# A change to a kernel

A Trainium2 kernel in raw Bass. Each change is traced through the code before it is run; then its result is given, and at the end why.

## The inputs

The reference program's inputs, by name, type and shape:

~~~text
x: float32 [1354, 128]
adj: int32 [1354, 1354]
L0_gnn_W: float32 [128, 128]
L0_gnn_a: float32 [256, 1]
L0_ffn_Wg: float32 [128, 8]
L0_ffn_bg: float32 [8]
L0_ffn_bias: float32 [8]
L0_ffn_W1: float32 [8, 128, 256]
L0_ffn_b1: float32 [8, 256]
L0_ffn_W2: float32 [8, 256, 128]
L0_ffn_b2: float32 [8, 128]
L1_gnn_W0: float32 [128, 128]
L1_gnn_W1: float32 [128, 128]
L1_gnn_a1: float32 [256, 1]
L1_gnn_W2: float32 [128, 128]
L1_gnn_a2: float32 [256, 1]
L1_gnn_W3: float32 [128, 128]
L1_gnn_a3: float32 [256, 1]
L1_ffn_router_w1: float32 [128, 64]
L1_ffn_router_b1: float32 [64]
L1_ffn_router_w2: float32 [64, 6]
L1_ffn_router_b2: float32 [6]
L1_ffn_expert_w1: float32 [6, 128, 128]
L1_ffn_expert_b1: float32 [6, 128]
L1_ffn_expert_w2: float32 [6, 128, 128]
L1_ffn_expert_b2: float32 [6, 128]
L1_ffn_expert_w3: float32 [6, 128, 128]
L1_ffn_expert_b3: float32 [6, 128]
L2_gnn_W: float32 [128, 128]
L2_gnn_a: float32 [64, 1]
L2_gnn_gamma: float32 [128]
L2_gnn_beta: float32 [128]
L2_ffn_weight: float32 [128, 128]
L2_ffn_bias: float32 [128]
L3_gnn_W: float32 [128, 128]
L3_gnn_a: float32 [256, 1]
L3_ffn_gate_w: float32 [128, 16]
L3_ffn_gate_b: float32 [16]
L3_ffn_w1: float32 [16, 128, 256]
L3_ffn_w2: float32 [16, 128, 256]
L3_ffn_w3: float32 [16, 256, 128]
~~~

## The kernel

This version passes the check below. Parts that the changes do not touch are left out, as marked.

~~~python
from contextlib import ExitStack
import concourse.bass as bass
from concourse import mybir
F32 = mybir.dt.float32
F32R = mybir.dt.float32r
BF16 = mybir.dt.bfloat16
I32 = mybir.dt.int32
U32 = mybir.dt.uint32
ALU = mybir.AluOpType
ACT = mybir.ActivationFunctionType
AX_X = mybir.AxisListType.X
P = 128
D = 128
LN_EPS = 1e-5
BANK = 512
AW = D + 2
SLOTS = 3
GATS = [("G0", 0.2), ("G1a", 0.01), ("G1b", 0.01), ("G1c", 0.01), ("G2", None), ("G3", 0.2)]
# ... lines 19 to 25 stand in the diff
    NT = -(-N // P)
    NP = NT * P
    LAST = N - (NT - 1) * P
    CHUNKS = [(c, min(BANK, NP - c)) for c in range(0, NP, BANK)]
    NCH = len(CHUNKS)
    GROUPS = [(b, b * SLOTS, min(SLOTS, NT - b * SLOTS)) for b in range(-(-NT // SLOTS))]
    NG = len(GROUPS)
    TPB = BANK // P
    assert NT % 2 == 1 and LAST < P
    EXPERTS_BEFORE = [sum(e for e, _ in MOES[:f]) for f in range(len(MOES))]
    with ExitStack() as ctx:
        def sb(name, shape, dt=F32):
            return ctx.enter_context(nc.sbuf_tensor(name, shape, dt))
        def sem(name):
            return ctx.enter_context(nc.semaphore(name))
        x = sb("x", [P, NT, D])
        xn = sb("xn", [P, NT, D])
        inT = sb("inT", [P, NP])
        maskT = sb("maskT", [P, NT, NP], BF16)
        mask_nat = [sb(f"mask_nat{b}", [P, NP], BF16) for b in range(2)]
# ... lines 46 to 57 left out
        w_ext = sb("w_ext", [P, len(GATS), D + 1])
        a_row = [[sb(f"a_row{g}_{h}", [P, D]) for h in range(2)] for g in range(len(GATS))]
        wa = sb("wa", [P, len(GATS), 2])
        wa_rep = [[sb(f"wa_rep{g}_{h}", [P, P]) for h in range(2)] for g in range(len(GATS))]
        dot_junk = sb("dot_junk", [P, D])
        w0 = sb("w0", [P, D])
        wh = sb("wh", [P, NT, AW])
# ... lines 65 to 68 left out
        f1_pos = sb("f1_pos", [P, NP])
        low = [sb(f"low{b}", [P, NP]) for b in range(2)]
        prob = [sb(f"prob{b}", [P, NP]) for b in range(2)]
        adj_i = [buf[:, 0:N].bitcast(I32) for buf in low]
        count_junk = f1_pos[:, 0:NP // 2].bitcast(BF16)[:, 0:N]
        inv_sum = sb("inv_sum", [P, NT])
        hp = sb("hp", [P, NT, D])
        hp_exp = sb("hp_exp", [P, NT, D])
        gate_w = [sb("gate_w0", [P, 8]), sb("gate_w1", [64, 6]), sb("gate_w2", [P, 16])]
        gate_b = [sb(f"gate_b{f}", [P, e]) for f, (e, _) in enumerate(MOES)]
# ... lines 79 to 81 left out
        router_h = sb("router_h", [64, NP])
# ... lines 83 to 87 left out
        top_at_f = sb("top_at_f", [P, NT, 8])
        top_w = sb("top_w", [P, NT, 4])
        disp = sb("disp", [P, NT, 16])
        disp_2 = sb("disp_2", [P, NT, 16])
# ... lines 92 to 107 stand in the diff
        gamma = sb("gamma", [P, D])
        beta = sb("beta", [P, D])
        ps = ctx.enter_context(nc.psum_tensor("ps", [P, 8, BANK], F32))
        TILE_BANKS, ROW_BANKS, MISC = 0, 4, 7
        def tiles_in(bank, n, width):
            return ps[:, bank, 0:n * width].rearrange("p (s w) -> p s w", w=width)
        def row_bank(c):
            return ps[:, ROW_BANKS + c, 0:CHUNKS[c][1]]
        def tile_out(t):
            return ps[:, t // TPB, (t % TPB) * P:(t % TPB + 1) * P]
        def cols(t):
            return slice(t * P, (t + 1) * P)
        x_in = sem("x_in")
# ... lines 121 to 126 stand in the diff
        dve_done = sem("dve_done")
        act_done = sem("act_done")
        pad_cleared = sem("pad_cleared")
        adj_used = sem("adj_used")
# ... lines 131 to 133 left out
        mask_copied = sem("mask_copied")
# ... lines 135 to 138 left out
        rows_made = sem("rows_made")
        inT_made = sem("inT_made")
# ... lines 141 to 150 left out
        prob_made = sem("prob_made")
        prob_used = sem("prob_used")
        att_made = sem("att_made")
# ... lines 154 to 162 left out
        disp_turned = sem("disp_turned")
        dispT_made = sem("dispT_made")
        bias_made = sem("bias_made")
        bias_added = sem("bias_added")
# ... lines 167 to 178 stand in the diff
        y_made = sem("y_made")
        y_used = sem("y_used")
        expert_used = sem("expert_used")
        lin_made = sem("lin_made")
        INPUTS = {name: i for i, name in enumerate(
            ["G0", "F0", "G1n", "G1a", "G1b", "G1c", "F1", "G2", "F2", "G3", "F3"])}
        TOKENS = {name: i for i, name in enumerate(
            ["G0", "F0", "G1n", "G1b", "G1c", "F1", "G2", "F2", "G3", "F3"])}
# ... lines 187 to 189 left out
        def row(name, lo, hi):
            ap = io[name]
            flat = ap.rearrange("a b -> (a b)") if len(ap.shape) == 2 else ap
            return flat[lo:hi].rearrange("(o n) -> o n", o=1).to_broadcast([P, hi - lo])
        param_loads = []
        for g, (w, a) in enumerate(GAT_PARAMS):
            param_loads.append((w_ext[:, g, 0:D], io[w]))
            if a:
                param_loads.append((a_row[g][0][:], row(a, 0, D)))
                param_loads.append((a_row[g][1][:], row(a, D, 2 * D)))
        param_loads += [
            (w0[:], io["L1_gnn_W0"]),
            (gate_w[0][:], io["L0_ffn_Wg"]), (gate_w[1][:], io["L1_ffn_router_w2"]),
            (gate_w[2][:], io["L3_ffn_gate_w"]),
            (gate_b[0][:], row("L0_ffn_bg", 0, 8)), (gate_b_more[:], row("L0_ffn_bias", 0, 8)),
            (gate_b[1][:], row("L1_ffn_router_b2", 0, 6)), (gate_b[2][:], row("L3_ffn_gate_b", 0, 16)),
            (router_w1[:], io["L1_ffn_router_w1"]),
            (router_b1[:], io["L1_ffn_router_b1"].rearrange("(p o) -> p o", o=1)),
            (bias_out[0][:], io["L0_ffn_b2"]), (bias_out[1][:], io["L1_ffn_expert_b3"]),
            (lin_wT[:], io["L2_ffn_weight"]), (lin_b[:], row("L2_ffn_bias", 0, D)),
            (gamma[:], row("L2_gnn_gamma", 0, D)), (beta[:], row("L2_gnn_beta", 0, D)),
        ]
# ... lines 212 to 233 stand in the diff
            sp.dma_start(x[:, 0:NT - 1, :], io["x"][0:(NT - 1) * P, :].rearrange("(t p) d -> p t d", p=P)).then_inc(x_in, 16)
            sp.wait_ge(pad_cleared, 1)
            sp.dma_start(x[0:LAST, NT - 1, :], io["x"][(NT - 1) * P:N, :]).then_inc(x_in, 16)
            for t in range(NT):
                rows = P if t < NT - 1 else LAST
                if t >= 2:
                    sp.wait_ge(adj_used, t - 1)
                if t == NT - 1:
# ... lines 242 to 256 stand in the diff
            sp.wait_ge(y_used, sum(e for e, _ in MOES))
            sp.dma_start(io["out"][0:(NT - 1) * P, :].rearrange("(t p) d -> p t d", p=P), x[:, 0:NT - 1, :]).then_inc(out_stored, 16)
            sp.dma_start(io["out"][(NT - 1) * P:N, :], x[0:LAST, NT - 1, :]).then_inc(out_stored, 16)
            sp.wait_ge(out_stored, 32)
        @block.gpsimd
        def _(pool):
# ... lines 263 to 274 left out
            pool.affine_select(out=ident[:], in_=ident[:], compare_op=ALU.not_equal, fill=1.0, base=0,
                               pattern=[[-1, P]], channel_multiplier=1)
            pool.affine_select(out=ident_h[:], in_=ident_h[:], compare_op=ALU.not_equal, fill=1.0, base=0,
                               pattern=[[-1, P]], channel_multiplier=1)
            pool.affine_select(out=real[:], in_=real[:], compare_op=ALU.is_gt, fill=0.0, base=N,
                               pattern=[[-P, NT]], channel_multiplier=-1)
            pool.affine_select(out=count[:], in_=count[:], compare_op=ALU.not_equal, fill=float(N), base=-N,
                               pattern=[[P, NT]], channel_multiplier=1)
            pool.iota(iota_e[:], pattern=[[1, 16]], base=0, channel_multiplier=0,
                      allow_small_or_imprecise_dtypes=True).then_inc(consts_made, 1)
            for dst, src in param_loads:
                pool.dma_start(dst, src).then_inc(params_in, 16)
            def rsqrt(n):
                pool.wait_ge(var_made, n)
                pool.tensor_tensor(rstd[:], var_eps[:], minus_half[:], ALU.pow).then_inc(rstd_made, 1)
# ... lines 290 to 309 stand in the diff
                rsqrt(n)
                if stage in ("F0", "F1", "F3"):
                    mixture(("F0", "F1", "F3").index(stage))
        @block.tensor
        def _(pe):
            def turn_masks():
                for t in range(NT):
                    half = 2 * (t % 2)
                    pe.wait_ge(mask_made, t + 1)
                    if t >= 2:
                        pe.wait_ge(mask_copied, t - 1)
                    out = ps[:, half:half + 2, :].rearrange("p b n -> p (b n)").bitcast(BF16)
                    for j in range(NT):
                        m = pe.transpose(out[:, cols(j)], mask_nat[t % 2][:, cols(j)], ident_h[:])
                    m.then_inc(mask_turned, 1)
            def rows_from_tiles(tiles):
                for c, (c0, w) in enumerate(CHUNKS):
                    for t in range(c0 // P, (c0 + w) // P):
                        m = pe.transpose(ps[:, ROW_BANKS + c, (t % TPB) * P:(t % TPB + 1) * P], tiles[:, t, :], ident[:])
                    m.then_inc(rows_made, 1)
# ... lines 330 to 332 left out
            def wait_input(name):
                pe.wait_ge(inT_made, NCH * (INPUTS[name] + 1))
            def attention(g):
                name, alpha = GATS[g]
                wait_input(name)
                a = SCORED.index(g) if alpha is not None else None
                if alpha is not None:
                    for c, (c0, w) in enumerate(CHUNKS):
                        w = min(w, N - c0)
                        m = pe.matmul(ps[:, ROW_BANKS + c, 0:w], wa_rep[g][1][:], inT[:, c0:c0 + w], start=True, stop=True)
                    m.then_inc(f2_made, 1)
                pe.wait_ge(sum_made, g + 1)
                for b, t0, n in GROUPS:
                    for t in range(t0, t0 + n):
                        m = pe.matmul(ps[:, b, (t - t0) * AW:(t - t0) * AW + D + 1], inT[:, cols(t)], w_ext[:, g, :],
                                      start=True, stop=True)
                    m.then_inc(wh_made, 1)
                if alpha is not None:
                    pe.wait_ge(f2_max_made, a + 1)
                    for c, (c0, w) in enumerate(CHUNKS):
                        m = pe.matmul(row_bank(c), wa_rep[g][0][:], inT[:, c0:c0 + w], start=True, stop=True)
# ... lines 354 to 373 stand in the diff
                    neighbours(2 * k + 2, 0)
                neighbours(NT - 2, 1)
                neighbours(NT - 1, 0, last=True)
            def mixture(f):
# ... lines 378 to 383 stand in the diff
                    m.then_inc(router_rows, 1)
                    pe.wait_ge(router_h_made, 1)
                src = router_h if kind == "relu2" else inT
# ... lines 387 to 396 stand in the diff
                def units(e, b, which, first=False):
                    if 0 in which:
                        pe.wait_ge(in_w_split, base + e + 1)
                    for u in which:
                        half, c = divmod(u, NCH)
                        c0, w = CHUNKS[c]
                        if not (first and u < ring):
                            pe.wait_ge(hid_made, UNITS * (base + e) + u - ring + 1)
# ... lines 405 to 421 stand in the diff
                        pe.wait_ge(bias_added, f + 1)
                    halves = (1,) if kind == "relu2" else (0, 1)
# ... lines 424 to 441 stand in the diff
                    for c, (c0, w) in enumerate(CHUNKS):
                        for t in range(c0 // P, (c0 + w) // P):
                            m = pe.transpose(ps[0:E, c, (t % TPB) * P:(t % TPB + 1) * P], disp[:, t, 0:E], ident[:])
                    m.then_inc(disp_turned, 1)
                    pe.wait_ge(dispT_made, f + 1)
# ... lines 447 to 463 stand in the diff
            pe.wait_ge(weights_made, 1)
            pe.wait_ge(mask_copied, NT)
            attention(0)
            normed_rows("F0")
# ... lines 468 to 470 left out
            for c, (c0, w) in enumerate(CHUNKS):
                pe.matmul(row_bank(c), w0[:], inT[:, c0:c0 + w], start=True, stop=True).then_inc(rows_made, 1)
            attention(1)
            for g, name in ((2, "G1b"), (3, "G1c")):
                pe.wait_ge(xn_made, TOKENS[name] + 1)
                rows_from_tiles(hp)
                attention(g)
            normed_rows("F1")
# ... lines 479 to 483 left out
            for t in range(NT):
                m = pe.matmul(tile_out(t), inT[:, cols(t)], lin_wT[:], start=True, stop=True)
# ... lines 486 to 488 left out
            normed_rows("F3")
            mixture(2)
        @block.scalar
        def _(act):
            chain = 0
            def copy_rows(name):
                for c, (c0, w) in enumerate(CHUNKS):
                    act.wait_ge(rows_made, NCH * INPUTS[name] + c + 1)
                    act.activation(inT[:, c0:c0 + w], row_bank(c), ACT.Copy).then_inc(inT_made, 1)
            def attention(g):
                _, alpha = GATS[g]
                for b, t0, n in GROUPS:
                    act.wait_ge(wh_made, NG * g + b + 1)
                    act.activation(wh[:, t0:t0 + n, 0:D + 1], tiles_in(b, n, AW)[:, :, 0:D + 1], ACT.Copy).then_inc(wh_copied, 1)
                if alpha is not None:
                    a = SCORED.index(g)
                    act.wait_ge(f2_shifted, a + 1)
# ... lines 506 to 512 stand in the diff
                    lower(0, 0, first=True)
                    lower(1, 1, first=True)
                    with act.Fori(1, (NT - 1) // 2) as k:
# ... lines 516 to 518 left out
                    for b, t0, n in GROUPS:
                        act.wait_ge(hp_made, NG * a + b + 1)
                        act.activation(hp_exp[:, t0:t0 + n, :], hp[:, t0:t0 + n, :], ACT.Exp).then_inc(hp_exp_made, 1)
            def mixture(f):
                E, kind = MOES[f]
                base = EXPERTS_BEFORE[f]
                exps = [0, 1, 3][f]
                if kind == "relu2":
                    act.wait_ge(router_rows, 1)
                    rows = ps[0:64, ROW_BANKS:ROW_BANKS + NCH, :].rearrange("p b n -> p (b n)")[:, 0:NP]
                    act.activation(router_h[:], rows, ACT.Relu, bias=router_b1[:]).then_inc(router_h_made, 1)
                    act.wait_ge(top_diff_made, exps + 1)
                    act.activation(route_exp[:, :, 0:E], logits[:, :, 0:E], ACT.Exp)
                    act.activation(top_w[:, :, 1], top_w[:, :, 0], ACT.Exp).then_inc(top_exp_made, 1)
                    exps += 1
                act.wait_ge(top_diff_made, exps + 1)
                act.activation(top_w[:, :, 1], top_w[:, :, 0], ACT.Exp).then_inc(top_exp_made, 1)
                def high_in(e, b, k, first=False):
# ... lines 537 to 556 stand in the diff
                        c0, w = CHUNKS[c]
                        act.wait_ge(unit_made, UNITS * (base + e) + u + 1)
                        if kind == "silu":
                            s = u % 2
# ... lines 561 to 581 stand in the diff
                    act.wait_ge(disp_turned, f + 1)
                    rows = ps[0:E, 0:NCH, :].rearrange("p b n -> p (b n)")[:, 0:NP]
                    act.activation(dispT[0:E, :], rows, ACT.Copy).then_inc(dispT_made, 1)
                units(1, 1, 0, first=True)
                with act.Fori(1, E // 2 - 1) as k:
                    units(2 * k, 0, k)
                    units(2 * k + 1, 1, k)
                units(E - 2, 0, E // 2 - 1)
                units(E - 1, 1, E // 2 - 1, last=True)
            copy_rows("G0")
            for t in range(NT):
# ... lines 593 to 595 left out
                act.activation(count_junk, mask_nat[t % 2][:, 0:N], ACT.Copy, accum_out=degree[:, t:t + 1]).then_inc(degree_made, 1)
            attention(0)
            copy_rows("F0")
# ... lines 599 to 606 left out
            copy_rows("F1")
# ... lines 608 to 613 left out
            copy_rows("F3")
            mixture(2)
        @block.vector
        def _(dve):
# ... lines 618 to 628 left out
            def normalise(src, dst):
                nonlocal norms
                norms += 1
                for t in range(NT):
                    ins = dve.bn_stats(stats[:, t, :], src[:, t, :])
# ... lines 634 to 639 left out
                for t in range(NT):
                    ins = dve.tensor_scalar(dst[:, t, :], src[:, t, :], moments[:, t, 0:1], rstd[:, t:t + 1],
                                            ALU.subtract, ALU.mult)
                return ins
            def attention(g):
                name, alpha = GATS[g]
                a = SCORED.index(g) if alpha is not None else None
                dve.wait_ge(inT_made, NCH * (INPUTS[name] + 1))
                dve.reduce_sum(inT[:, N:N + 1], inT[:, 0:N], AX_X).then_inc(sum_made, 1)
# ... lines 649 to 657 stand in the diff
                    dve.wait_ge(f2_max_made, a + 1)
                    dve.wait_ge(wh_copied, NG * (g + 1))
                    link(dve.scalar_tensor_tensor(f2_shift[:], wh[:, :, D], f2_max[:], real[:], ALU.subtract, ALU.mult))
                    dve.tensor_scalar(f2_alpha[:], f2_shift[:], alpha, None, ALU.mult).then_inc(f2_shifted, 1)
                    dve.wait_ge(f1_made, a + 1)
                    dve.tensor_scalar(f1_pos[:], rows[:, 0:NP], f2_max[:], 0.0, ALU.add, ALU.max).then_inc(f1_read, 1)
# ... lines 664 to 684 stand in the diff
                    link(dve.reciprocal(inv_sum[:, t0:t0 + n], acc[:, :, D + 1]))
                    ins = dve.tensor_tensor(hp[:, t0:t0 + n, :], acc[:, :, 0:D], each(inv_sum[:, t0:t0 + n], D), ALU.mult)
                    if alpha is None:
# ... lines 688 to 690 left out
                if alpha is None:
                    return
                for b, t0, n in GROUPS:
                    dve.wait_ge(hp_exp_made, NG * a + b + 1)
                    e = hp_exp[:, t0:t0 + n, :]
                    h = hp[:, t0:t0 + n, :]
                    link(dve.tensor_scalar(e, e, 1.0, -1.0, ALU.min, ALU.add))
                    ins = dve.tensor_tensor(h, h, e, ALU.max)
                    if name not in ("G1a", "G1b"):
                        link(ins)
                        ins = dve.tensor_tensor(x[:, t0:t0 + n, :], x[:, t0:t0 + n, :], h, ALU.add)
# ... lines 702 to 704 left out
            def mixture(f):
                E, kind = MOES[f]
                base = EXPERTS_BEFORE[f]
# ... lines 708 to 718 stand in the diff
                    dve.memset(logits[:, :, E:wide], -1e30)
                link(dve.tensor_tensor(lg, tiles_in(MISC, NT, E), along_tiles(gate_b[f][:]), ALU.add))
                if f == 0:
# ... lines 722 to 729 left out
                if kind == "relu2":
                    link(dve.tensor_tensor(lg, lg, each(top[:, :, 0], E), ALU.subtract))
                    dve.tensor_tensor(top_w[:, :, 0], top[:, :, 1], top[:, :, 0], ALU.subtract).then_inc(top_diff_made, 1)
                    exps += 1
                    dve.wait_ge(top_exp_made, exps)
                    link(dve.reduce_sum(route_sum[:], route_exp[:, :, 0:E], AX_X))
                    link(dve.reciprocal(top_w[:, :, 2], route_sum[:]))
                    link(dve.tensor_scalar(top_w[:, :, 1], top_w[:, :, 1], -1.0, None, ALU.add))
                    dve.tensor_tensor(top_w[:, :, 0], top_w[:, :, 1], top_w[:, :, 2], ALU.mult).then_inc(top_diff_made, 1)
                else:
                    dve.tensor_tensor(top_w[:, :, 0], top[:, :, 1], top[:, :, 0], ALU.subtract).then_inc(top_diff_made, 1)
# ... lines 741 to 743 left out
                link(dve.tensor_tensor(top_w[:, :, 3], top_w[:, :, 1], top_w[:, :, 2], ALU.mult))
                places = along_tiles(iota_e[:, 0:E])
                for q, dst in enumerate((disp, disp_2)):
                    link(dve.tensor_tensor(dst[:, :, 0:E], places, each(top_at_f[:, :, q], E), ALU.is_equal))
# ... lines 748 to 774 stand in the diff
                    for c, (c0, w) in enumerate(CHUNKS):
                        if c < NCH - 1:
                            dve.wait_ge(y_made, (NCH - 1) * (base + e) + c + 1)
                        else:
                            dve.wait_ge(expert_used, base + e + 1)
                        for t in range(c0 // P, (c0 + w) // P):
# ... lines 781 to 800 stand in the diff
                    step(2 * k + 1, 1)
                combine(E - 1)
                dve.wait_ge(y_used, base + E)
            def token_input(src=None):
# ... lines 805 to 818 left out
            def copy_out(t):
                dve.wait_ge(mask_turned, t + 1)
                half = 2 * (t % 2)
                src = ps[:, half:half + 2, :].rearrange("p b n -> p (b n)").bitcast(BF16)[:, 0:NP]
                dve.tensor_copy(maskT[:, :, cols(t)], src.rearrange("p (j n) -> p j n", n=P)).then_inc(mask_copied, 1)
# ... lines 824 to 835 left out
            dve.tensor_copy(wh[:, :, D + 1], count[:])
            for g in SCORED:
                for h in range(2):
                    dst = wa[:, g, h:h + 1]
                    link(dve.tensor_tensor_reduce(dot_junk[:], w_ext[:, g, 0:D], a_row[g][h][:], 1.0, 0.0,
                                                  ALU.mult, ALU.add, dst))
                    dve.tensor_scalar(wa_rep[g][h][:], ones[:], dst, None, ALU.mult)
            link(dve.memset(w_ext[:, :, D], 0.0))
            for g in SCORED:
                ins = dve.tensor_copy(w_ext[:, g, D:D + 1], wa[:, g, 1:2])
# ... lines 846 to 857 left out
            link(normalise(hp, hp_exp))
            link(dve.tensor_tensor(hp_exp[:], hp_exp[:], along_tiles(gamma[:]), ALU.mult))
            link(dve.tensor_tensor(hp_exp[:], hp_exp[:], along_tiles(beta[:]), ALU.add))
            link(dve.tensor_tensor(x[:], x[:], hp_exp[:], ALU.add))
            token_input()
            dve.wait_ge(lin_made, 1)
            lin_out = ps[:, 0:NCH, :].rearrange("p b n -> p (b n)")[:, 0:NP].rearrange("p (t d) -> p t d", d=D)
            link(dve.tensor_tensor(hp_exp[:], lin_out, along_tiles(lin_b[:]), ALU.add))
# ... lines 866 to 871 left out
def kernel(**inputs):
# ... lines 873 to 876 left out
    arrays, io = {}, {}
    for name, value in inputs.items():
# ... lines 879 to 891 left out
        io[name] = nc.dram_tensor(f"in_{name}", a.shape, mybir.dt.from_np(a.dtype), kind="ExternalInput").ap()
    io["out"] = nc.dram_tensor("out", inputs["x"].shape, F32, kind="ExternalOutput").ap()
# ... lines 894 to 896 left out
~~~

## The check

Each version is built for the chip and then run in the instruction-level simulator with its race detector on. The run must end, and the outputs must be finite and agree with the reference within bounds. A version can fail by a data race, a semaphore race, a deadlock, NaN or inf, wrong values, a read of memory that it has not written, or a refusal by the build. The simulator fills memory that was never written with NaN and refuses most reads of bytes that still belong to an earlier tile.

## Change 1, to the kernel above

~~~diff
--- before.py
+++ after.py
@@ -19,7 +19,8 @@
 SCORED = [g for g, (_, alpha) in enumerate(GATS) if alpha is not None]
 MOES = [(8, "relu"), (6, "relu2"), (16, "silu")]
 BIAS_AT = 768
-HID_RING = 4
+OUT_AT, OUT_END = [256, 256, 512], [512, 384, 768]
+SPLIT = [256, 128, 512]
 UNITS = 6
 def build(nc, io):
     N = io["x"].shape[0]
@@ -92,16 +93,14 @@
         dispT = sb("dispT", [8, NP])
         bias_out = [sb("bias_out0", [8, D]), sb("bias_out1", [6, D])]
         w_exp = [sb(f"w_exp{b}", [P, BIAS_AT + 2]) for b in range(2)]
-        w_hi = [sb(f"w_hi{b}", [P, BIAS_AT], F32R) for b in range(2)]
-        w_lo = [sb(f"w_lo{b}", [P, BIAS_AT], F32R) for b in range(2)]
+        w_hi = [sb(f"w_hi{b}", [P, max(SPLIT)], F32R) for b in range(2)]
+        w_lo = [sb(f"w_lo{b}", [P, max(SPLIT)], F32R) for b in range(2)]
         in_hi = sb("in_hi", [P, NP], F32R)
         in_lo = sb("in_lo", [P, NP], F32R)
-        hid_f = [buf[:, :, :].rearrange("p t d -> p (t d)")[:, i * BANK:(i + 1) * BANK] for buf in (hp, hp_exp) for i in range(2)]
-        hid_hi = [sb(f"hid_hi{b}", [P, 2, NP], F32R) for b in range(2)]
-        hid_lo = [sb(f"hid_lo{b}", [P, 2, NP], F32R) for b in range(2)]
-        mask_r = [in_hi, in_lo]
-        wh_hi, wh_lo = [buf[:, :, :].rearrange("p h n -> p (h n)")[:, 0:NT * AW].rearrange("p (t w) -> p t w", w=AW)
-                        for buf in (hid_hi[0], hid_lo[0])]
+        hid = [sb(f"hid{b}", [P, 2, NP]) for b in range(2)]
+        wh_part = [hid[0][:, h, :].bitcast(BF16)[:, 0:NT * AW].rearrange("p (t w) -> p t w", w=AW) for h in range(2)] + [
+            hid[1][:, 0, :].bitcast(BF16)[:, 0:NT * AW].rearrange("p (t w) -> p t w", w=AW)]
+        wh_rest = sb("wh_rest", [P, NT, AW])
         silu = [f1_pos[:, b * BANK:(b + 1) * BANK] for b in range(2)]
         lin_wT = sb("lin_wT", [P, D])
         lin_b = sb("lin_b", [P, D])
@@ -121,6 +120,7 @@
         adj_in = [sem(f"adj_in{b}") for b in range(2)]
         params_in = sem("params_in")
         experts_in = [sem(f"experts_in{b}") for b in range(2)]
+        experts_out_in = [sem(f"experts_out_in{b}") for b in range(2)]
         out_stored = sem("out_stored")
         pool_made = sem("pool_made")
         consts_made = sem("consts_made")
@@ -167,12 +167,8 @@
         unit_made = sem("unit_made")
         silu_made = sem("silu_made")
         hid_made = sem("hid_made")
-        hid_hi_made = sem("hid_hi_made")
-        hid_lo_made = sem("hid_lo_made")
         in_w_split = sem("in_w_split")
-        out_w_split = sem("out_w_split")
         in_w_high = sem("in_w_high")
-        out_w_high = sem("out_w_high")
         in_hi_made = sem("in_hi_made")
         in_lo_made = sem("in_lo_made")
         wh_split = sem("wh_split")
@@ -212,22 +208,23 @@
         PARAMS = 16 * len(param_loads)
         X_LOADS = 32
         def expert_loads(f, e, b):
+            def one(name):
+                return io[name][bass.ds(e, 1)].rearrange("e p n -> (e p) n")
+            biases = w_exp[b][:, BIAS_AT:BIAS_AT + 2]
             if f == 0:
-                return [(w_exp[b][:, 0:256], io["L0_ffn_W1"][bass.ds(e, 1)].rearrange("e p n -> (e p) n")),
-                        (w_exp[b][:, 256:512].rearrange("p (c n) -> p c n", c=2),
-                         io["L0_ffn_W2"][bass.ds(e, 1)].rearrange("e (c p) n -> (e p) c n", c=2)),
-                        (w_exp[b][:, BIAS_AT:BIAS_AT + 2], io["L0_ffn_b1"][bass.ds(e, 1)].rearrange("e p n -> (e p) n"))]
+                return [(w_exp[b][:, 0:256], one("L0_ffn_W1")), (biases, one("L0_ffn_b1"))]
             if f == 1:
-                return [(w_exp[b][:, i * P:(i + 1) * P],
-                         io[f"L1_ffn_expert_w{i + 1}"][bass.ds(e, 1)].rearrange("e p n -> (e p) n")) for i in range(3)] + [
-                    (w_exp[b][:, BIAS_AT:BIAS_AT + 2], io["L1_ffn_expert_b12"][bass.ds(e, 1)].rearrange("e p n -> (e p) n"))]
-            return [(w_exp[b][:, 0:256], io["L3_ffn_w1"][bass.ds(e, 1)].rearrange("e p n -> (e p) n")),
-                    (w_exp[b][:, 256:512], io["L3_ffn_w2"][bass.ds(e, 1)].rearrange("e p n -> (e p) n")),
-                    (w_exp[b][:, 512:768].rearrange("p (c n) -> p c n", c=2),
-                     io["L3_ffn_w3"][bass.ds(e, 1)].rearrange("e (c p) n -> (e p) c n", c=2))]
-        LOADS = [3, 4, 3]
-        OUT_AT, OUT_END = [256, 256, 512], [512, 384, 768]
+                return [(w_exp[b][:, i * P:(i + 1) * P], one(f"L1_ffn_expert_w{i + 1}")) for i in range(2)] + [
+                    (biases, one("L1_ffn_expert_b12"))]
+            return [(w_exp[b][:, 0:256], one("L3_ffn_w1")), (w_exp[b][:, 256:512], one("L3_ffn_w2"))]
+        def output_load(f, e, b):
+            src = io[["L0_ffn_W2", "L1_ffn_expert_w3", "L3_ffn_w3"][f]][bass.ds(e, 1)]
+            n = OUT_END[f] - OUT_AT[f]
+            return (w_exp[b][:, OUT_AT[f]:OUT_END[f]].rearrange("p (c n) -> p c n", n=D),
+                    src.rearrange("e (c p) n -> (e p) c n", c=n // D))
+        LOADS = [2, 3, 2]
         LOADED_BEFORE = [sum(16 * LOADS[q] * (MOES[q][0] // 2) for q in range(f)) for f in range(len(MOES))]
+        OUT_LOADED_BEFORE = [16 * EXPERTS_BEFORE[f] // 2 for f in range(len(MOES))]
         block = ctx.enter_context(nc.Block())
         @block.sync
         def _(sp):
@@ -242,15 +239,16 @@
                     sp.wait_ge(pad_cleared, 2)
                 sp.dma_start(adj_i[t % 2][0:rows, :], io["adj"][t * P:t * P + rows, :]).then_inc(adj_in[t % 2], 16)
             for f, (E, _) in enumerate(MOES):
-                def load(e, b):
-                    sp.wait_ge(out_w_split, EXPERTS_BEFORE[f] + e - 1)
+                def load(e, b, first=False):
+                    if not first or f > 0:
+                        sp.wait_ge(hid_made, UNITS * (EXPERTS_BEFORE[f] + e - 1))
                     for dst, src in expert_loads(f, e, b):
                         sp.dma_start(dst, src).then_inc(experts_in[b], 16)
+                    if not first or f > 0:
+                        sp.wait_ge(expert_used, EXPERTS_BEFORE[f] + e - 1)
+                    sp.dma_start(*output_load(f, e, b)).then_inc(experts_out_in[b], 16)
                 for b in range(2):
-                    if f > 0:
-                        sp.wait_ge(out_w_split, EXPERTS_BEFORE[f] + b - 1)
-                    for dst, src in expert_loads(f, b, b):
-                        sp.dma_start(dst, src).then_inc(experts_in[b], 16)
+                    load(b, b, first=True)
                 with sp.Fori(1, E // 2) as k:
                     for b in range(2):
                         load(2 * k + b, b)
@@ -290,20 +288,13 @@
             def mixture(f):
                 E, kind = MOES[f]
                 base = EXPERTS_BEFORE[f]
-                def low_halves(e, b, lo, hi, high, done):
-                    pool.wait_ge(high, base + e + 1)
-                    pool.tensor_tensor(w_lo[b][:, lo:hi], w_exp[b][:, lo:hi], w_hi[b][:, lo:hi].bitcast(F32),
-                                       ALU.subtract).then_inc(done, 1)
-                def step(e, b, last=False):
-                    if not last:
-                        low_halves(e + 1, 1 - b, 0, OUT_AT[f], in_w_high, in_w_split)
-                    low_halves(e, b, OUT_AT[f], OUT_END[f], out_w_high, out_w_split)
-                low_halves(0, 0, 0, OUT_AT[f], in_w_high, in_w_split)
-                with pool.Fori(0, E // 2 - 1) as k:
-                    step(2 * k, 0)
-                    step(2 * k + 1, 1)
-                step(E - 2, 0)
-                step(E - 1, 1, last=True)
+                def low_halves(e, b):
+                    pool.wait_ge(in_w_high, base + e + 1)
+                    pool.tensor_tensor(w_lo[b][:, 0:SPLIT[f]], w_exp[b][:, 0:SPLIT[f]],
+                                       w_hi[b][:, 0:SPLIT[f]].bitcast(F32), ALU.subtract).then_inc(in_w_split, 1)
+                with pool.Fori(0, E // 2) as k:
+                    low_halves(2 * k, 0)
+                    low_halves(2 * k + 1, 1)
             n = 0
             for stage in ("G0", "F0", "G1n", "F1", "G2", "G2 inside", "F2", "G3", "F3"):
                 n += 1
@@ -354,20 +345,28 @@
                     m.then_inc(f1_made, 1)
                 pe.wait_ge(wh_copied, NG * (g + 1))
                 if alpha is None:
-                    pe.wait_ge(wh_split, 2)
+                    pe.wait_ge(wh_split, 5)
+                    pe.wait_ge(mask_copied, NT)
                 def neighbours(j, b, first=False, last=False):
-                    pe.wait_ge(prob_made, NT * g + 1 + j)
-                    pairs = ((prob, wh),) if alpha is not None else ((mask_r, wh_hi), (mask_r, wh_lo))
+                    if alpha is not None:
+                        pe.wait_ge(prob_made, NT * a + 1 + j)
+                        left = prob[b]
+                        rights = [wh[:, bass.ds(j, 1), :].rearrange("p o n -> p (o n)")]
+                    else:
+                        left = maskT[:, bass.ds(j, 1), :].rearrange("p o n -> p (o n)")
+                        rights = [part[:, bass.ds(j, 1), :].rearrange("p o n -> p (o n)") for part in wh_part]
                     for bank, t0, n in GROUPS:
                         for t in range(t0, t0 + n):
-                            for q, (left, right) in enumerate(pairs):
-                                m = pe.matmul(ps[:, bank, (t - t0) * AW:(t - t0 + 1) * AW], left[b][:, cols(t)],
-                                              right[:, bass.ds(j, 1), :].rearrange("p o n -> p (o n)"),
-                                              start=first and t == t0 and q == 0, stop=last and q == len(pairs) - 1,
+                            for q, right in enumerate(rights):
+                                m = pe.matmul(ps[:, bank, (t - t0) * AW:(t - t0 + 1) * AW], left[:, cols(t)], right,
+                                              start=first and t == t0 and q == 0, stop=last and q == len(rights) - 1,
                                               skip_group_check=True)
                         if last and bank < NG - 1:
                             m.then_inc(att_made, 1)
-                    m.then_inc(att_made if last else prob_used, 1)
+                    if last:
+                        m.then_inc(att_made, 1)
+                    elif alpha is not None:
+                        m.then_inc(prob_used, 1)
                 neighbours(0, 0, first=True)
                 with pe.Fori(0, (NT - 3) // 2) as k:
                     neighbours(2 * k + 1, 1)
@@ -378,6 +377,7 @@
                 E, kind = MOES[f]
                 base = EXPERTS_BEFORE[f]
                 wait_input(f"F{[0, 1, 3][f]}")
+                pe.wait_ge(in_lo_made, NCH * (f + 1))
                 if kind == "relu2":
                     for c, (c0, w) in enumerate(CHUNKS):
                         m = pe.matmul(ps[0:64, ROW_BANKS + c, 0:w], router_w1[:], inT[:, c0:c0 + w], start=True, stop=True)
@@ -387,10 +387,10 @@
                 for t in range(NT):
                     m = pe.matmul(ps[:, MISC, t * E:(t + 1) * E], src[:, cols(t)], gate_w[f][:], start=True, stop=True)
                 m.then_inc(logits_made, 1)
-                def product(out, left, right, first=True, last=True):
-                    pe.matmul(out, left[0], right[0], start=first, stop=False)
+                def product(out, left, right):
+                    pe.matmul(out, left[0], right[0], start=True, stop=False)
                     pe.matmul(out, left[0], right[1], start=False, stop=False)
-                    return pe.matmul(out, left[1], right[0], start=False, stop=last)
+                    return pe.matmul(out, left[1], right[0], start=False, stop=True)
                 def w_cols(b, lo):
                     return w_hi[b][:, lo:lo + P], w_lo[b][:, lo:lo + P]
                 ring = 2 if kind == "silu" else 4
@@ -405,17 +405,18 @@
                         s = (UNITS * b + u) % ring
                         x_halves = in_hi[:, c0:c0 + w], in_lo[:, c0:c0 + w]
                         if kind == "relu2" and half == 1:
-                            pe.wait_ge(hid_lo_made, UNITS * (base + e) + c + 1)
-                            x_halves = hid_hi[b][:, 0, c0:c0 + w], hid_lo[b][:, 0, c0:c0 + w]
-                        if kind == "silu":
+                            pe.wait_ge(hid_made, UNITS * (base + e) + c + 1)
+                            m = pe.matmul(ps[:, 3 + s, 0:w], w_exp[b][:, P:2 * P], hid[b][:, 0, c0:c0 + w],
+                                          start=True, stop=True)
+                        elif kind == "silu":
                             product(ps[:, 3 + 2 * s, 0:w], w_cols(b, half * P), x_halves)
                             m = product(ps[:, 4 + 2 * s, 0:w], w_cols(b, 256 + half * P), x_halves)
                         else:
                             m = product(ps[:, 3 + s, 0:w], w_cols(b, half * P), x_halves)
                         m.then_inc(unit_made, 1)
-                def output(e, b, first=False):
-                    pe.wait_ge(hid_lo_made, UNITS * (base + e + 1))
-                    pe.wait_ge(out_w_split, base + e + 1)
+                def output(e, b, k, first=False):
+                    pe.wait_ge(hid_made, UNITS * (base + e + 1))
+                    pe.wait_ge(experts_out_in[b], OUT_LOADED_BEFORE[f] + 16 * (k + 1))
                     if not first:
                         pe.wait_ge(y_used, base + e)
                     elif f < 2:
@@ -424,18 +425,18 @@
                     for c, (c0, w) in enumerate(CHUNKS):
                         for t in range(c0 // P, (c0 + w) // P):
                             for q, half in enumerate(halves):
-                                m = product(tile_out(t), (hid_hi[b][:, half, cols(t)], hid_lo[b][:, half, cols(t)]),
-                                            w_cols(b, OUT_AT[f] + q * P), first=q == 0, last=q == len(halves) - 1)
+                                m = pe.matmul(tile_out(t), hid[b][:, half, cols(t)],
+                                              w_exp[b][:, OUT_AT[f] + q * P:OUT_AT[f] + (q + 1) * P],
+                                              start=q == 0, stop=q == len(halves) - 1)
                         m.then_inc(y_made if c < NCH - 1 else expert_used, 1)
-                def step(e, b):
+                def step(e, b, k, first=False):
                     if kind == "relu2":
                         units(e, b, range(0, NCH))
-                        output(e - 1, 1 - b)
+                        output(e - 1, 1 - b, k + b - 1, first)
                         units(e, b, range(NCH, UNITS))
                     else:
                         units(e, b, range(UNITS))
-                        output(e - 1, 1 - b)
-                pe.wait_ge(in_lo_made, NCH * (f + 1))
+                        output(e - 1, 1 - b, k + b - 1, first)
                 units(0, 0, range(UNITS), first=True)
                 if f < 2:
                     pe.wait_ge(disp_made, f + 1)
@@ -447,17 +448,11 @@
                     for t in range(NT):
                         m = pe.matmul(tile_out(t), dispT[0:E, cols(t)], bias_out[f][:], start=True, stop=True)
                     m.then_inc(bias_made, 1)
-                if kind == "relu2":
-                    units(1, 1, range(0, NCH))
-                    output(0, 0, first=True)
-                    units(1, 1, range(NCH, UNITS))
-                else:
-                    units(1, 1, range(UNITS))
-                    output(0, 0, first=True)
+                step(1, 1, 0, first=True)
                 with pe.Fori(1, E // 2) as k:
-                    step(2 * k, 0)
-                    step(2 * k + 1, 1)
-                output(E - 1, 1)
+                    step(2 * k, 0, k)
+                    step(2 * k + 1, 1, k)
+                output(E - 1, 1, E // 2 - 1)
             pe.wait_ge(consts_made, 1)
             normed_rows("G0")
             turn_masks()
@@ -506,7 +501,7 @@
                     act.activation(f2_exp[:], f2_shift[:], ACT.Exp).then_inc(f2_exp_made, 1)
                     def lower(j, b, first=False):
                         if not first:
-                            act.wait_ge(prob_made, NT * g + j - 1)
+                            act.wait_ge(prob_made, NT * a + j - 1)
                         act.wait_ge(f1_read, a + 1)
                         act.activation(low[b][:], f1_pos[:], ACT.Exp, bias=f2_alpha[:, bass.ds(j, 1)],
                                        scale=alpha - 1.0).then_inc(low_made, 1)
@@ -537,20 +532,9 @@
                     act.wait_ge(experts_in[b], LOADED_BEFORE[f] + 16 * LOADS[f] * (k + 1))
                     if not first or f > 0:
                         act.wait_ge(unit_made, UNITS * (base + e - 1))
-                    act.activation(w_hi[b][:, 0:OUT_AT[f]], w_exp[b][:, 0:OUT_AT[f]], ACT.Copy).then_inc(in_w_high, 1)
-                def high_out(e, b, first=False):
-                    if not first or f > 0:
-                        act.wait_ge(expert_used, base + e - 1)
-                    out = slice(OUT_AT[f], OUT_END[f])
-                    act.activation(w_hi[b][:, out], w_exp[b][:, out], ACT.Copy).then_inc(out_w_high, 1)
-                def hidden_high(e, b, u):
-                    half, c = divmod(u, NCH)
-                    c0, w = CHUNKS[c]
-                    act.wait_ge(hid_made, UNITS * (base + e) + u + 1)
-                    act.activation(hid_hi[b][:, half, c0:c0 + w], hid_f[(UNITS * b + u) % HID_RING][:, 0:w],
-                                   ACT.Copy).then_inc(hid_hi_made, 1)
+                    act.activation(w_hi[b][:, 0:SPLIT[f]], w_exp[b][:, 0:SPLIT[f]], ACT.Copy).then_inc(in_w_high, 1)
                 def units(e, b, k, first=False, last=False):
-                    if not first or f > 0:
+                    if kind != "silu" and (not first or f > 0):
                         act.wait_ge(expert_used, base + e - 1)
                     for u in range(UNITS):
                         half, c = divmod(u, NCH)
@@ -561,21 +545,13 @@
                             if not first or b or u >= 2:
                                 act.wait_ge(hid_made, UNITS * (base + e) + u - 1)
                             act.activation(silu[s][:, 0:w], ps[:, 3 + 2 * s, 0:w], ACT.Silu).then_inc(silu_made, 1)
-                            if u:
-                                hidden_high(e, b, u - 1)
                         else:
-                            s = (UNITS * b + u) % HID_RING
-                            if not (first and b == 0 and u < HID_RING):
-                                act.wait_ge(hid_lo_made, UNITS * (base + e) + u - HID_RING + 1)
+                            s = (UNITS * b + u) % 4
                             bias = w_exp[b][:, BIAS_AT + half:BIAS_AT + half + 1]
-                            act.activation(hid_hi[b][:, half, c0:c0 + w], ps[:, 3 + s, 0:w], ACT.Relu,
-                                           bias=bias).then_inc(hid_hi_made, 1)
-                            act.activation(hid_f[s][:, 0:w], ps[:, 3 + s, 0:w], ACT.Relu, bias=bias).then_inc(hid_made, 1)
+                            act.activation(hid[b][:, half, c0:c0 + w], ps[:, 3 + s, 0:w], ACT.Relu,
+                                           bias=bias).then_inc(hid_made, 1)
                         if u == NCH - 1 and not last:
                             high_in(e + 1, 1 - b, k + b, first and b == 0)
-                    if kind == "silu":
-                        hidden_high(e, b, UNITS - 1)
-                    high_out(e, b, first)
                 high_in(0, 0, 0, first=True)
                 units(0, 0, 0, first=True)
                 if f < 2:
@@ -649,9 +625,14 @@
                 rows = ps[:, ROW_BANKS:ROW_BANKS + NCH, :].rearrange("p b n -> p (b n)")
                 if alpha is None:
                     dve.wait_ge(wh_copied, NG * (g + 1))
-                    dve.tensor_copy(wh_hi, wh[:]).then_inc(wh_split, 1)
-                    dve.wait_ge(wh_split, 1)
-                    dve.tensor_tensor(wh_lo, wh[:], wh_hi.bitcast(F32), ALU.subtract).then_inc(wh_split, 1)
+                    rest = wh[:]
+                    for q in range(3):
+                        dve.tensor_copy(wh_part[q], rest).then_inc(wh_split, 1)
+                        if q < 2:
+                            dve.wait_ge(wh_split, 2 * q + 1)
+                            dve.tensor_tensor(wh_rest[:], rest, wh_part[q], ALU.subtract).then_inc(wh_split, 1)
+                            dve.wait_ge(wh_split, 2 * q + 2)
+                            rest = wh_rest[:]
                 if alpha is not None:
                     dve.wait_ge(f2_made, a + 1)
                     dve.tensor_reduce(f2_max[:], rows[:, 0:N], AX_X, ALU.max).then_inc(f2_max_made, 1)
@@ -664,21 +645,18 @@
                     dve.wait_ge(f2_exp_made, a + 1)
                 def weights(j, b, first=False):
                     if not first:
-                        dve.wait_ge(prob_used, (NT - 1) * g + j - 1)
+                        dve.wait_ge(prob_used, (NT - 1) * a + j - 1)
                     mask = maskT[:, bass.ds(j, 1), :].rearrange("p o n -> p (o n)")
-                    if alpha is None:
-                        dve.wait_ge(mask_copied, NT)
-                        dve.tensor_copy(mask_r[b][:], mask).then_inc(prob_made, 1)
-                        return
                     dve.wait_ge(low_made, NT * a + j + 1)
                     dve.scalar_tensor_tensor(prob[b][:], low[b][:], f2_exp[:, bass.ds(j, 1)], mask,
                                              ALU.max, ALU.mult).then_inc(prob_made, 1)
-                weights(0, 0, first=True)
-                weights(1, 1, first=True)
-                with dve.Fori(1, (NT - 1) // 2) as k:
-                    weights(2 * k, 0)
-                    weights(2 * k + 1, 1)
-                weights(NT - 1, 0)
+                if alpha is not None:
+                    weights(0, 0, first=True)
+                    weights(1, 1, first=True)
+                    with dve.Fori(1, (NT - 1) // 2) as k:
+                        weights(2 * k, 0)
+                        weights(2 * k + 1, 1)
+                    weights(NT - 1, 0)
                 for b, t0, n in GROUPS:
                     dve.wait_ge(att_made, NG * g + b + 1)
                     acc = tiles_in(b, n, AW)
@@ -708,11 +686,11 @@
                 exps = [0, 1, 3][f]
                 lg = logits[:, :, 0:E]
                 wide = max(E, 8)
-                dve.wait_ge(inT_made, NCH * (INPUTS[("F0", "F1", "F3")[f]] + 1))
                 for c, (c0, w) in enumerate(CHUNKS):
-                    dve.tensor_copy(in_hi[:, c0:c0 + w], inT[:, c0:c0 + w]).then_inc(in_hi_made, 1)
+                    dve.wait_ge(rows_made, NCH * INPUTS[("F0", "F1", "F3")[f]] + c + 1)
+                    dve.tensor_copy(in_hi[:, c0:c0 + w], row_bank(c)).then_inc(in_hi_made, 1)
                     dve.wait_ge(in_hi_made, NCH * f + c + 1)
-                    dve.tensor_tensor(in_lo[:, c0:c0 + w], inT[:, c0:c0 + w], in_hi[:, c0:c0 + w].bitcast(F32),
+                    dve.tensor_tensor(in_lo[:, c0:c0 + w], row_bank(c), in_hi[:, c0:c0 + w].bitcast(F32),
                                       ALU.subtract).then_inc(in_lo_made, 1)
                 dve.wait_ge(logits_made, f + 1)
                 if wide > E:
@@ -748,27 +726,13 @@
                     link(dve.tensor_tensor(dst[:, :, 0:E], dst[:, :, 0:E], each(top_w[:, :, 2 + q], E), ALU.mult))
                 dve.tensor_tensor(disp[:, :, 0:E], disp[:, :, 0:E], disp_2[:, :, 0:E], ALU.add).then_inc(disp_made, 1)
                 dve.wait_ge(disp_made, f + 1)
-                def low_half(e, b, u):
-                    half, c = divmod(u, NCH)
-                    c0, w = CHUNKS[c]
-                    dve.wait_ge(hid_hi_made if kind == "silu" else hid_made, UNITS * (base + e) + u + 1)
-                    dve.tensor_tensor(hid_lo[b][:, half, c0:c0 + w], hid_f[(UNITS * b + u) % HID_RING][:, 0:w],
-                                      hid_hi[b][:, half, c0:c0 + w].bitcast(F32), ALU.subtract).then_inc(hid_lo_made, 1)
-                def units(e, b, which, first=False):
-                    for u in which:
-                        if kind == "silu":
-                            c0, w = CHUNKS[u % NCH]
-                            if not (first and b == 0 and u < HID_RING):
-                                dve.wait_ge(hid_lo_made, UNITS * (base + e) + u - HID_RING + 1)
-                            dve.wait_ge(silu_made, UNITS * e + u + 1)
-                            dve.tensor_tensor(hid_f[(UNITS * b + u) % HID_RING][:, 0:w], silu[u % 2][:, 0:w],
-                                              ps[:, 4 + 2 * (u % 2), 0:w], ALU.mult).then_inc(hid_made, 1)
-                            if u:
-                                low_half(e, b, u - 1)
-                        else:
-                            low_half(e, b, u)
-                    if kind == "silu":
-                        low_half(e, b, UNITS - 1)
+                def units(e, b):
+                    for u in range(UNITS if kind == "silu" else 0):
+                        half, c = divmod(u, NCH)
+                        c0, w = CHUNKS[c]
+                        dve.wait_ge(silu_made, UNITS * e + u + 1)
+                        dve.tensor_tensor(hid[b][:, half, c0:c0 + w], silu[u % 2][:, 0:w],
+                                          ps[:, 4 + 2 * (u % 2), 0:w], ALU.mult).then_inc(hid_made, 1)
                 def combine(e, first=False):
                     if not first:
                         dve.wait_ge(y_used, base + e)
@@ -781,20 +745,15 @@
                             ins = dve.scalar_tensor_tensor(x[:, t, :], tile_out(t), disp[:, t, bass.ds(e, 1)], x[:, t, :],
                                                            ALU.mult, ALU.add)
                     ins.then_inc(y_used, 1)
-                units(0, 0, range(UNITS), first=True)
+                units(0, 0)
                 if f < 2:
                     dve.wait_ge(bias_made, f + 1)
                     dve.tensor_tensor(x[:], x[:], ps[:, 0:NCH, :].rearrange("p b n -> p (b n)")[:, 0:NP]
                                       .rearrange("p (t d) -> p t d", d=D), ALU.add).then_inc(bias_added, 1)
                     dve.wait_ge(bias_added, f + 1)
                 def step(e, b, first=False):
-                    if kind == "relu2":
-                        units(e, b, range(NCH))
-                        combine(e - 1, first)
-                        units(e, b, range(NCH, UNITS))
-                    else:
-                        units(e, b, range(UNITS))
-                        combine(e - 1, first)
+                    units(e, b)
+                    combine(e - 1, first)
                 step(1, 1, first=True)
                 with dve.Fori(1, E // 2) as k:
                     step(2 * k, 0)
~~~

### Trace

1. The diff, in order.
 - `HID_RING` goes; `OUT_AT` and `OUT_END` move to the top, and `SPLIT = [256, 128, 512]` is new.
 - `w_hi`/`w_lo` shrink to 512 columns. `hid_f`, `hid_hi` and `hid_lo` become `hid[2]` in fp32. `wh_part` is three BF16 views over `hid`, and `wh_rest` is new.
 - `experts_out_in[2]` is added; four hid/out-weight semaphores go.
 - Loads split into `expert_loads` (input weights, biases) and `output_load`, with new SP waits.
 - Pool splits input weights only.
 - PE attention: `maskT` and three BF16 parts for G2; `prob_made` indexed by `a`.
 - PE mixture: `in_lo_made` wait first; plain fp32 output products; relu2's second layer in fp32.
 - ACT: one relu into `hid`; silu no longer waits for `expert_used`.
 - DVE: three-way split of `wh`; no mask copies; `in_hi`/`in_lo` come from `row_bank(c)`; silu products go straight to `hid`.

2. Sizes. `UNITS = 6` is 2·NCH, so NCH = 3. With NT odd, NT is 9 or 11. `wh_part` needs NT·130 BF16 elements, and each view of `hid[...][:, h, :]` has 2·NT·128. It fits: for NT = 11, 1430 against 2816. The SBUF total falls: two `[P, 2, NP]` F32 buffers replace four F32R ones, and 2·2·256 columns leave `w_hi`/`w_lo`. `wh_rest` adds NT·130 words.

3. G2 split. `wh_split` goes 1 (copy q=0), 2 (subtract), 3 (copy), 4 (subtract), 5 (copy q=2). DVE waits for 1, 2, 3 and 4 in turn, and PE waits for 5. Could a part be read unwritten? No: all AW columns of `wh` are copied, including count column D+1, set once from `count`. Old readers of `hid` are F1's second-layer and output matmuls, covered by DVE's earlier `expert_used` wait. F3's DVE writes to `hid` come after `att_made`, which covers the reads of the parts. Both matmul operands are BF16.

4. G2 accumulation. `start` is true only for t == t0, q == 0 and j = 0, and later columns of that bank find clear bits and overwrite. This is the single-`first_mm` idiom the Trainium skill gives in its PSUM page. q = 1, 2 add to q = 0. It closes.

5. Probability counters. For G3, g = 5 and a = 4. DVE has made 4·NT before it. PE waits `NT * a + 1 + j`, ACT's `lower` waits `NT * a + j - 1`, and DVE waits `(NT - 1) * a + j - 1`. G2 increments neither counter now. The three agree.

6. Row banks in mixtures. DVE waits `rows_made` at `NCH * INPUTS[...] + c + 1` and reads `row_bank(c)`. Who overwrites banks 4 to 6 next? The router matmuls or units on PE, both behind `pe.wait_ge(in_lo_made, NCH * (f + 1))`, now placed first. Writes are closed. However, ACT's `copy_rows` waits for the same value and reads the same bank, with nothing between the two engines. The Trainium skill's PSUM page counts two engines reading one bank × quadrant at once as a collision. Whether the detector reports read against read is not shown, so this stays a possible fault.

7. Hidden buffers. Relu kinds: ACT writes `hid[b]` after `expert_used >= base+e-1`, so the output of e-2 has finished reading. Silu: DVE's `step(e-1)` ends in `combine(e-2)`, which waits `expert_used` base+e-1 on its last chunk, before `units(e, b)`. That replaces the removed ACT wait. Closed.

8. Output-load counters. Slot totals before f are 16·EXPERTS_BEFORE/2: 0, 64, 112. In F0, `output(0, 0, 0)` waits for 16. In the loop, `output(2k-1, 1, k-1)` waits 16·k on slot 1 and `output(2k, 0, k)` waits 16·(k+1) on slot 0. The last, expert 7, uses k = 3 and waits 64. Four loads per slot give 64.

9. Can SP deadlock? Load e waits `hid_made` 6·(base+e-1), the units through e-2, then `expert_used` base+e-1, the outputs through e-2. Output(e-2) runs in PE step(e-1), whose units need input load e-1, already issued. ACT's `high_in(e)` inside units(e-1) needs load e, and the only waits before that load are for units through e-2 and, for output load e-1, outputs through e-3. No cycle.

10. Overwriting `w_exp` inside one mixture. Input columns of slot b are read by ACT, Pool and, for relu2, PE. Completed hid units of e-2 imply all of these, since PE units wait for `in_w_split`. Output columns wait for `expert_used`. In F0, inputs are 0:256 and output 256:512. In F1, inputs are 0:256 and output 256:384. In F3, inputs are 0:512 and output 512:768. Within each mixture they are disjoint.

11. Across mixtures, does the early input load touch the previous mixture's output columns? F0 to F1: new inputs are 0:256 and biases 768:770, old output 256:512. Disjoint. F1 to F3: new inputs include `(w_exp[b][:, 256:512], one("L3_ffn_w2"))`, old output is `w_exp[b][:, 256:384]`. They overlap by 128 columns.

12. The waits there. At f = 2 the base is 14. `load(0, 0, first=True)` waits `hid_made >= 6*(14+0-1) = 78`, then issues both input DMAs. Only afterwards does it wait `expert_used >= 13`. The previous SP wait was for F1's output load 5: `expert_used >= 8+5-1 = 12`, so only global experts 0 to 11 are known used. Global expert 12 is F1's e = 4 in slot 0. Its PE `output(4, 0, ...)` waits `hid_made >= 6*(8+4+1) = 78`, the very value that releases the DMA, and reads `w_exp[0][:, 256:384]`. In `step(5, 1, 2)`, PE still does three units of e = 5 before that output. Nothing orders the DMA write after this read. The old code waited on `out_w_split`, which protected these columns.

13. Slot 1 repeats it: `load(1, 1)` waits `hid_made >= 84`, while `output(5, 1)` waits for the same 84 and reads `w_exp[1][:, 256:384]`. `expert_used >= 14` comes after the input DMAs. Could another semaphore cover it? `experts_in` gates only ACT's later read, and no other SP wait stands between them. The race remains.

14. Forecast. The unordered `w_exp[b][:, 256:384]` access at F1 to F3 exists on every schedule, because the semaphores supply no edge. Wrong values could follow, but the race detector should name the pair first. The shared reading of `row_bank(c)` by ACT and DVE is a weaker, earlier candidate in the same class. No build refusal or deadlock was found. A data race is expected.

Verdict before the run: it fails with a data race (chance of passing: 5 in 100).

### Result

The version failed with a data race.

~~~text
PsumBankConflict: PSUM bank conflict (core 0): Activation READ(ps) and the earlier DVE READ(ps) both use PSUM bank 4, partitions 0-31, and nothing orders them: the earlier instruction is DVE instruction #179 and engine Activation is only synchronized with DVE instructions through #178.
Prior Instruction I-3506 : DVE TensorCopy wait:S[rows_made]>=4 out=[dt.float32r@in_hi_set:[[1408, 128], [1, 512]]] in=[dt.float32@ps_set+2048:[[4096, 128], [1, 512]]]  update:S[in_hi_made]++1
Current Instruction I-2480 : ACT Activation wait:S[rows_made]>=4 out=[dt.float32@inT_set:[[1408, 128], [1, 512]]] in=[dt.float32@ps_set+2048:[[4096, 128], [1, 512]], 0, 1, 0] func=ActivationFunctionType.Copy  update:S[inT_made]++1
~~~

## Trying a fix

Step 6 found this: at `rows_made` >= 4, ACT I-2480 and DVE #179, I-3506, both read PSUM bank 4. DVE can follow ACT through `inT_made`. Steps 11 to 13 name a second fault: F3's input loads need the `expert_used` wait before overwriting `w_exp[b][:, 256:384]`.

~~~diff
--- before.py
+++ after.py
@@ -243,4 +243,6 @@
                     if not first or f > 0:
                         sp.wait_ge(hid_made, UNITS * (EXPERTS_BEFORE[f] + e - 1))
+                    if first and f == 2:
+                        sp.wait_ge(expert_used, EXPERTS_BEFORE[f] + e - 1)
                     for dst, src in expert_loads(f, e, b):
                         sp.dma_start(dst, src).then_inc(experts_in[b], 16)
@@ -688,5 +690,5 @@
                 wide = max(E, 8)
                 for c, (c0, w) in enumerate(CHUNKS):
-                    dve.wait_ge(rows_made, NCH * INPUTS[("F0", "F1", "F3")[f]] + c + 1)
+                    dve.wait_ge(inT_made, NCH * INPUTS[("F0", "F1", "F3")[f]] + c + 1)
                     dve.tensor_copy(in_hi[:, c0:c0 + w], row_bank(c)).then_inc(in_hi_made, 1)
                     dve.wait_ge(in_hi_made, NCH * f + c + 1)
~~~

ACT's copy of chunk c now completes before DVE reads that bank, and PE still waits for `in_lo_made` before reuse. F3's input loads wait for `expert_used` 13 and 14, counts that F1 reaches without them, so no cycle arises. No buffer or increment is added. The remaining risk is another fault in the large rewrite, such as precision or an overlap on a left-out line. Chance of passing: 84 in 100.

The patched version passed the check.

The run confirms the patched version passes; it was not run on a chip. By the code the patch cures both faults, but neither hunk was tested alone, so the pass does not show that the SP hunk was needed. It gives up the overlap of DVE's split with Activation's copy of the same chunk, but keeps the PSUM source. At F3, SP's first input loads now also wait for F1's outputs, which the overlap of columns requires. F1's first loads need no such wait.

## Why change 1 failed

The rule that decides is in the message and in the Trainium skill's PSUM page: two engines may not use one bank and quadrant at once, reads against reads included. Before the change, DVE waited for `inT_made` and read `inT` in SBUF, so it left the bank alone.

The second fault has its own rule, by the code: a DMA may overwrite columns that another engine reads, as PE does here, only after a wait that cannot pass before that engine's last read has finished. `out_w_split` did this for the output columns, and `hid_made` does not, though it does for the input columns.

A chip would be harmed whenever the two reads overlap: that page measures wrong data and an error status for such reads. No chip run of this version is shown.

The trace in hindsight. The forecast of a data race was right. Its leading cause was not the reported one: step 6 found the reported pair but left it "a possible fault", and step 14 ranked it below the weight overlap.

Step 14 is false in calling the `row_bank(c)` pair "weaker" ("earlier" is right) and in "the race detector should name the pair first", said of `w_exp`. The bank 4 pair in F0 also has no edge on any schedule, and it was named first. Step 6 left the detector's view of two reads open; the message settles that it reports them.

The counts in steps 8, 12 and 13 recompute correctly, with 78, 84, 12 and 13 among them. The weight overlap of steps 11 to 13 holds by the code, though no run reported it.

To carry over. When a change moves an operand from an SBUF copy back to its PSUM source, list every other engine that reads or writes that bank with no order against the new read, because two unordered reads by different engines already conflict where they share a quadrant. When a load is split in two, check that the wait guarding the old columns still precedes the part that overlaps them.
